# A change to a kernel

A Trainium2 kernel in raw Bass. Each change is traced through the code before it is run; then its result is given, and at the end why.

## The inputs

The reference program's inputs, by name, type and shape:

~~~text
dense_ctx: float32 [1024, 16]
ids: int32 [1024, 39]
tbl_0: float32 [1000, 16]
tbl_1: float32 [10000, 16]
tbl_2: float32 [1000, 16]
tbl_3: float32 [1000, 16]
tbl_4: float32 [100000, 16]
tbl_5: float32 [10000, 16]
tbl_6: float32 [1000, 16]
tbl_7: float32 [1000, 16]
tbl_8: float32 [10000, 16]
tbl_9: float32 [1000, 16]
tbl_10: float32 [100000, 16]
tbl_11: float32 [1000, 16]
tbl_12: float32 [10000, 16]
tbl_13: float32 [10000, 16]
tbl_14: float32 [1000, 16]
tbl_15: float32 [1000000, 16]
tbl_16: float32 [10000, 16]
tbl_17: float32 [10000, 16]
tbl_18: float32 [100000, 16]
tbl_19: float32 [10000, 16]
tbl_20: float32 [1000, 16]
tbl_21: float32 [100000, 16]
tbl_22: float32 [1000000, 16]
tbl_23: float32 [1000000, 16]
tbl_24: float32 [10000, 16]
tbl_25: float32 [1000, 16]
tbl_26: float32 [100000, 16]
tbl_27: float32 [1000, 16]
tbl_28: float32 [1000, 16]
tbl_29: float32 [1000, 16]
tbl_30: float32 [10000, 16]
tbl_31: float32 [1000, 16]
tbl_32: float32 [10000, 16]
tbl_33: float32 [1000, 16]
tbl_34: float32 [10000, 16]
tbl_35: float32 [100000, 16]
tbl_36: float32 [10000, 16]
tbl_37: float32 [1000, 16]
tbl_38: float32 [1000, 16]
W_top1: float32 [400, 512]
b_top1: float32 [512]
W_top2: float32 [512, 256]
b_top2: float32 [256]
W_top3: float32 [256, 1]
L0_rec_f0: float32 [1521, 128]
L0_rec_f1: float32 [4992, 128]
L0_rec_f2: float32 [4992, 128]
~~~

## The kernel

This version passes the check below.

~~~python
from contextlib import ExitStack
import numpy as np
import concourse.bass as bass
from concourse import mybir
F32 = mybir.dt.float32
F32R = mybir.dt.float32r
I32 = mybir.dt.int32
U32 = mybir.dt.uint32
ALU = mybir.AluOpType
ACT = mybir.ActivationFunctionType
AX = mybir.AxisListType
BATCH = 1024
NF = 39
D = 16
M = 128
DENSE = 16
H1, H2 = 512, 256
P = 128
FP = NF + 1
CHUNK_B = P // D
QUAD = 4
COLS = QUAD * P
QUAD_B = QUAD * CHUNK_B
QUADS = BATCH // QUAD_B
TILES = BATCH // P
TILE_QUADS = QUADS // TILES
TILE_CHUNKS = TILE_QUADS * QUAD
CHUNKS = QUADS * QUAD
SHIFTS = (NF + 1) // 2
BLOCK_SHIFTS = 3
BLOCKS = -(-SHIFTS // BLOCK_SHIFTS)
GF = 4
GROUPS = -(-NF // GF)
GROUP_F = [min(GF, NF - GF * j) for j in range(GROUPS)]
POSITIONS = QUAD * GROUPS
DVE_GROUPS = [0, 3, 5, 8]
ACT_GROUPS = [j for j in range(GROUPS) if j not in DVE_GROUPS]
DVE_F = sum(GROUP_F[j] for j in DVE_GROUPS)
ACT_F = sum(GROUP_F[j] for j in ACT_GROUPS)
ADDS = len(ACT_GROUPS) - 2
LAST = len(ACT_GROUPS) - 1
FOLDS = 5
Y_BANKS = 5
assert GROUPS % Y_BANKS == 0 and all(GROUP_F[j] == GF for j in range(GROUPS - 1))
assert ACT_GROUPS[-1] == GROUPS - 1 and GROUP_F[-1] == GF - 1
DVE_PAIRS = [0, 4, 8, 13, 17, 21, 25]
ACT_PAIRS_HI = [1, 5, 9, 14, 18, 22, 26]
DVE_PAIRS_LO = [3, 7, 11, 16, 20, 24, 28]
PE_W0 = [5, 9, 13, 18, 22, 26, 30]
ACT_CUR0_LO, ACT_CUR0_HI = 33, 1
DVE_CUR0_LO, DVE_CROSS0, DVE_CUR0_HI = 34, 38, 2
PE_GRAM = 5
ACT_GRAM = 9
DVE_FOLD = [1, 3, 5, 6, 8]
L2_FEATURES = [range(NF * i // 3, NF * (i + 1) // 3) for i in range(3)]
L2_FEATURES_END = [range(NF * i // 2, NF * (i + 1) // 2) for i in range(2)]
LO = 3 * P
PAIR_SLOTS = 2
SLOTS = 3
FIRST_HALF = 4
GATHERED_AT = 9
EARLY_F = BLOCKS * BLOCK_SHIFTS - 1
def taken(groups, pos):
    c, last = divmod(pos, GROUPS)
    return c * sum(GROUP_F[j] for j in groups) + sum(GROUP_F[j] for j in groups if j <= last)
def build(nc, dense, ids, tables, w_top1, b_top1, w_top2, b_top2, w_top3, w0_pair, w0_twin, f1, f2,
          identity, out):
    scratch = nc.dram_tensor("x0_by_column", [BATCH * D, FP], F32, kind="Internal").ap()
    scratch_tiles = scratch.rearrange("(b d) f -> b (d f)", d=D)
    scratch_chunks = scratch.rearrange("(n p) f -> p n f", p=P)
    rows = NF + BLOCKS * BLOCK_SHIFTS - 1
    scratchT = nc.dram_tensor("x0_by_feature", [rows, BATCH * D], F32, kind="Internal").ap()
    scratchT_samples = scratchT.rearrange("f (b d) -> b f d", d=D)
    with ExitStack() as ctx:
        def sb(name, shape, dt=F32):
            return ctx.enter_context(nc.sbuf_tensor(name, shape, dt))
        def psum(name, shape):
            return ctx.enter_context(nc.psum_tensor(name, shape, F32))
        def sem(name):
            return ctx.enter_context(nc.semaphore(name))
        w1_hi = sb("w1_hi", [P, NF * M], F32R)
        w1_lo = sb("w1_lo", [P, NF * M], F32R)
        w2_sb = sb("w2_sb", [P, NF * M])
        w0_hi = sb("w0_hi", [P, BLOCKS, M], F32R)
        w0_lo = sb("w0_lo", [P, BLOCKS, M], F32R)
        ident = sb("ident", [P, P])
        wt3 = sb("wt3", [P, H2 // P])
        bt1 = sb("bt1", [P, H1 // P])
        bt2 = sb("bt2", [P, H2 // P])
        ids_sb = sb("ids_sb", [P, NF], I32)
        gathered_x = sb("gathered_x", [P, NF, D])
        permuted_x = sb("permuted_x", [P, D, FP])
        x_next = sb("x_next", [P, QUAD, FP])
        x_dve = sb("x_dve", [P, QUAD, FP])
        x_act = sb("x_act", [P, QUAD, FP])
        x_diag = sb("x_diag", [P, 2, QUAD, CHUNK_B * FP])
        x_rep = sb("x_rep", [P, COLS])
        x_shift = sb("x_shift", [P, BLOCKS, COLS])
        pairs = sb("pairs", [P, PAIR_SLOTS, COLS])
        pairs_hi = sb("pairs_hi", [P, SLOTS, COLS], F32R)
        pairs_lo = sb("pairs_lo", [P, SLOTS, COLS], F32R)
        cur0_hi = sb("cur0_hi", [P, COLS], F32R)
        cur0_lo = sb("cur0_lo", [P, COLS], F32R)
        scaled = sb("scaled", [P, 2, len(ACT_GROUPS), GF * M])
        acc = sb("acc", [P, 2, 2 * M])
        fold = sb("fold", [P, 2, 2 * M])
        cur1 = sb("cur1", [P, 2, M])
        gram = sb("gram", [P, FP, 2 * P])
        cross0T = sb("cross0T", [P, BATCH])
        cross1T = sb("cross1T", [P, BATCH])
        cross2T = sb("cross2T", [P, BATCH])
        denseT = sb("denseT", [P, BATCH])
        stage = gram[:, :, :].rearrange("p f b -> p (f b)")
        f1_stage = stage[:, 0:NF * M]
        o = NF * M
        pair_stage = stage[:, o:o + BLOCKS * M].rearrange("p (j m) -> p j m", m=M)
        o += BLOCKS * M
        twin_stage = stage[:, o:o + BLOCKS * M].rearrange("p (j m) -> p j m", m=M)
        dense_sb = scaled[:, 0, 0, 0:TILES * DENSE].rearrange("p (t k) -> p t k", k=DENSE)
        blocks1, blocks2 = H1 // P, H2 // P
        h1T = [x_shift[:, 0:blocks1, :], scaled[:, 0, 0:blocks1, :]]
        h2T = [x_shift[:, blocks1:blocks1 + blocks2, :], scaled[:, 1, 0:blocks2, :]]
        y_sb = [x_shift[0:1, blocks1 + blocks2, :], x_rep[0:1, :]]
        wt1 = gram[:, 0:4 * blocks1, 0:P].rearrange("p (k n) m -> p k n m", n=blocks1)
        wt2 = gram[:, 4 * blocks1:4 * blocks1 + blocks1 * blocks2, 0:P].rearrange(
            "p (k n) m -> p k n m", n=blocks2)
        y_ps = psum("y_ps", [P, Y_BANKS, 512])
        out2_ps = psum("out2_ps", [P, 512])
        cur0_ps = psum("cur0_ps", [P, 512])
        gram_ps = psum("gram_ps", [P, 512])
        h2_ps = [[y_ps[:, 4, :], out2_ps[:, :]], [y_ps[:, 0, :], y_ps[:, 1, :]]]
        result_ps = [cur0_ps[0:1, :], gram_ps[0:1, :]]
        s_ids = sem("s_ids")
        s_gathered_early = sem("s_gathered_early")
        s_gathered = sem("s_gathered")
        s_permuted = sem("s_permuted")
        s_scratch = sem("s_scratch")
        s_scratchT = sem("s_scratchT")
        s_first_quad = sem("s_first_quad")
        s_first_tile = sem("s_first_tile")
        s_x = sem("s_x")
        s_shift0 = sem("s_shift0")
        s_rep = sem("s_rep")
        s_shift1 = sem("s_shift1")
        s_diag = sem("s_diag")
        s_ident_in = sem("s_ident_in")
        s_w0_in = sem("s_w0_in")
        s_f1_in = sem("s_f1_in")
        s_rest_in = sem("s_rest_in")
        s_mlp_w_in = sem("s_mlp_w_in")
        s_dense_in = sem("s_dense_in")
        s_out = sem("s_out")
        s_zero = sem("s_zero")
        s_zeroD = sem("s_zeroD")
        s_w0 = sem("s_w0")
        s_w0_hi = sem("s_w0_hi")
        s_w0_lo = sem("s_w0_lo")
        s_w1_hi = sem("s_w1_hi")
        s_w1_lo = sem("s_w1_lo")
        s_x_act = sem("s_x_act")
        s_x_dve = sem("s_x_dve")
        s_pairs = sem("s_pairs")
        s_pairs_hi = sem("s_pairs_hi")
        s_pairs_lo = sem("s_pairs_lo")
        s_cur0 = sem("s_cur0")
        s_cur0_hi = sem("s_cur0_hi")
        s_cur0_lo = sem("s_cur0_lo")
        s_cross0 = sem("s_cross0")
        s_y = sem("s_y")
        s_acc = sem("s_acc")
        s_scaled = sem("s_scaled")
        s_added = sem("s_added")
        s_fold = sem("s_fold")
        s_gram_ps = sem("s_gram_ps")
        s_gram = sem("s_gram")
        s_out2_ps = sem("s_out2_ps")
        s_mlp_in = sem("s_mlp_in")
        s_dT_ps = sem("s_dT_ps")
        s_h_ps = sem("s_h_ps")
        s_h = sem("s_h")
        block = ctx.enter_context(nc.Block())
        @block.sync
        def _(sp):
            def load_ids(q):
                sp.dma_start(ids_sb[:, :], ids[bass.ds(q * QUAD_B, P), :]).then_inc(s_ids, 16)
            def load_x(q):
                sp.dma_start(x_next[:, :, :],
                             scratch_chunks[:, bass.ds(q * QUAD, QUAD), :]).then_inc(s_x, 16)
            def load_diag(q, par):
                for k in range(CHUNK_B):
                    sp.dma_start(x_diag[k * D:(k + 1) * D, par, :, k * FP:(k + 1) * FP],
                                 scratch_chunks[k * D:(k + 1) * D, bass.ds(q * QUAD, QUAD), :]
                                 ).then_inc(s_diag, 16)
            def load_shift(q, half):
                j0, j1 = (0, FIRST_HALF) if half == 0 else (FIRST_HALF, BLOCKS)
                for s in range(BLOCK_SHIFTS):
                    at = slice(s * NF, (s + 1) * NF)
                    source = bass.AP(tensor=scratchT.tensor, offset=(s + j0 * BLOCK_SHIFTS) * BATCH * D + q * COLS,
                                     ap=[[BATCH * D, NF], [BLOCK_SHIFTS * BATCH * D, j1 - j0], [1, COLS]])
                    sp.dma_start(x_shift[at, j0:j1, :], source).then_inc(s_shift1 if half else s_shift0, 16)
            def load_rep(q):
                for s in range(BLOCK_SHIFTS):
                    sp.dma_start(x_rep[s * NF:(s + 1) * NF, :],
                                 scratchT[0:NF, bass.ds(q * COLS, COLS)]).then_inc(s_rep, 16)
            def load_pair_factors(q, first):
                if not first:
                    sp.wait_ge(s_pairs, BLOCKS * (q - 1) + FIRST_HALF)
                load_shift(q, 0)
                if not first:
                    sp.wait_ge(s_pairs, BLOCKS * q)
                load_rep(q)
                load_shift(q, 1)
            def load_quad(q, half, first, second):
                if not first:
                    sp.wait_ge(s_diag, 16 * CHUNK_B * q)
                    sp.wait_ge(s_x_act, q)
                    sp.wait_ge(s_x_dve, q)
                load_x(q)
                if not (first or second):
                    sp.wait_ge(s_gram_ps, QUAD * (q - 1))
                load_diag(q, half)
            def write_by_feature(q0):
                sp.wait_ge(s_gathered, q0 * (16 * NF // TILE_QUADS) + 16 * (NF - EARLY_F))
                tile_rows = bass.ds(q0 * QUAD_B, P)
                sp.dma_start(scratchT_samples[tile_rows, 0:NF, :], gathered_x[:, :, :]).then_inc(s_scratchT, 16)
                sp.dma_start(scratchT_samples[tile_rows, NF:rows, :],
                             gathered_x[:, 0:EARLY_F, :]).then_inc(s_scratchT, 16)
            def write_first_by_feature():
                sp.wait_ge(s_gathered_early, 16 * EARLY_F)
                for row in (0, NF):
                    sp.dma_start(scratchT_samples[0:P, row:row + EARLY_F, :],
                                 gathered_x[:, 0:EARLY_F, :]).then_inc(s_scratchT, 16)
                sp.wait_ge(s_gathered, 16 * (NF - EARLY_F))
                for b0, b1, landed in ((0, QUAD_B, s_first_quad), (QUAD_B, P, s_first_tile)):
                    sp.dma_start(scratchT_samples[b0:b1, EARLY_F:NF, :],
                                 gathered_x[b0:b1, EARLY_F:NF, :]).then_inc(landed, 16)
            def write_by_column(q0):
                sp.wait_ge(s_permuted, q0 + TILE_QUADS)
                sp.dma_start(scratch_tiles[bass.ds(q0 * QUAD_B, P), :],
                             permuted_x[:, :, :].rearrange("p d f -> p (d f)")).then_inc(s_scratch, 16)
            def tile(q0, last):
                for i in range(TILE_QUADS):
                    q = q0 + i
                    if i == 0:
                        write_by_feature(q0)
                        write_by_column(q0)
                        if not last:
                            load_ids(q0 + TILE_QUADS)
                        sp.wait_ge(s_scratchT, q0 * (32 // TILE_QUADS) + 32)
                        sp.wait_ge(s_scratch, q0 * (16 // TILE_QUADS) + 16)
                    load_pair_factors(q, False)
                    load_quad(q, i % 2, False, False)
            load_ids(0)
            write_first_by_feature()
            sp.wait_ge(s_scratchT, 32)
            sp.wait_ge(s_first_quad, 16)
            sp.wait_ge(s_zeroD, 3)
            load_pair_factors(0, True)
            write_by_column(0)
            load_ids(TILE_QUADS)
            sp.wait_ge(s_scratch, 16)
            load_quad(0, 0, True, False)
            sp.wait_ge(s_first_tile, 16)
            for q in range(1, TILE_QUADS):
                load_pair_factors(q, False)
                load_quad(q, q % 2, False, q == 1)
            with sp.Fori(TILE_QUADS, QUADS - 2 * TILE_QUADS + 1, TILE_QUADS) as q0:
                tile(q0, False)
            tile(QUADS - TILE_QUADS, True)
            for half in range(2):
                sp.wait_ge(s_h, 2 * (blocks1 + blocks2) + half + 1)
                sp.dma_start(out[half * 512:(half + 1) * 512, :].rearrange("b a -> a b"),
                             y_sb[half]).then_inc(s_out, 16)
            sp.wait_ge(s_out, 32)
        @block.gpsimd
        def _(pool):
            def gather(f, landed=s_gathered):
                pool.indirect_dma_start(gathered_x[:, f, :], None, tables[f],
                                        bass.IndirectOffsetOnAxis(ids_sb[:, f:f + 1].bitcast(U32), 0)
                                        ).then_inc(landed, 16)
            def permute():
                pool.tensor_copy(permuted_x[:, :, 0:NF],
                                 gathered_x[:, :, :].rearrange("p f d -> p d f")).then_inc(s_permuted, TILE_QUADS)
            def add_chunk(n, par):
                for k in range(1, LAST):
                    pool.wait_ge(s_scaled, n * ACT_F + taken(ACT_GROUPS, ACT_GROUPS[k]))
                    if k > 1:
                        pool.wait_ge(s_added, n * ADDS + k - 1)
                    pool.tensor_tensor(scaled[:, par, 0, :], scaled[:, par, 0, :], scaled[:, par, k, :],
                                       ALU.add).then_inc(s_added, 1)
            def start_gathers(t, first=False):
                pool.wait_ge(s_ids, 16 * (t + 1))
                if first:
                    pool.wait_ge(s_first_quad, 16)
                    pool.wait_ge(s_first_tile, 16)
                pool.wait_ge(s_scratchT, 32 * t)
            share = [NF * i // TILE_CHUNKS for i in range(TILE_CHUNKS + 1)]
            early = TILE_CHUNKS - GATHERED_AT
            def tile(t, more):
                for c in range(TILE_CHUNKS):
                    if c == GATHERED_AT:
                        pool.wait_ge(s_gathered, 16 * NF * (t + 2) - 16 * EARLY_F)
                        pool.wait_ge(s_scratch, 16 * (t + 1))
                    if c == GATHERED_AT + 1 and more:
                        start_gathers(t + 2)
                    add_chunk(t * TILE_CHUNKS + c, c % 2)
                    if c < GATHERED_AT:
                        i = c + early
                        for f in range(share[i], share[i + 1]):
                            gather(f)
                    if c == GATHERED_AT:
                        permute()
                    if c > GATHERED_AT and more:
                        i = c - GATHERED_AT
                        for f in range(share[i - 1] if i > 1 else 0, share[i] if c < TILE_CHUNKS - 1 else share[early]):
                            gather(f)
            pool.memset(permuted_x[:, :, NF:FP], 1.0).then_inc(s_zero, 1)
            pool.wait_ge(s_ids, 16)
            for f in range(NF):
                gather(f, s_gathered_early if f < EARLY_F else s_gathered)
            pool.wait_ge(s_gathered_early, 16 * EARLY_F)
            pool.wait_ge(s_gathered, 16 * (NF - EARLY_F))
            pool.wait_ge(s_zero, 1)
            permute()
            start_gathers(1, True)
            for f in range(share[early]):
                gather(f)
            with pool.Fori(0, TILES - 2) as t:
                tile(t, True)
            tile(TILES - 2, False)
            with pool.Fori(0, TILE_CHUNKS // 2) as c2:
                for par in range(2):
                    add_chunk((TILES - 1) * TILE_CHUNKS + 2 * c2 + par, par)
        @block.tensor
        def _(pe):
            def layer0(q, j, first):
                pe.wait_ge(s_pairs_lo, BLOCKS * q + j + 1)
                if j == 0 and not first:
                    pe.wait_ge(s_cur0_lo, 2 * q)
                hi, lo = pairs_hi[:, j % SLOTS, :], pairs_lo[:, j % SLOTS, :]
                pe.matmul(cur0_ps[:, :], w0_hi[:, j, :], hi, start=(j == 0), stop=False)
                pe.matmul(cur0_ps[:, :], w0_lo[:, j, :], hi, start=False, stop=False)
                pe.matmul(cur0_ps[:, :], w0_hi[:, j, :], lo, start=False,
                          stop=(j == BLOCKS - 1)).then_inc(s_cur0, 1)
            def gram_chunk(q, c, n, par, first):
                pe.wait_ge(s_fold, FOLDS * (n + 1))
                pe.wait_ge(s_diag, 16 * CHUNK_B * (q + 1))
                if not first:
                    pe.wait_ge(s_gram, n)
                pe.matmul(gram_ps[:, 0:CHUNK_B * FP], cur1[:, c % 2, :],
                          x_diag[:, bass.ds(par, 1), c, :].rearrange("p a n -> p (a n)"),
                          start=True, stop=True).then_inc(s_gram_ps, 1)
            def bank_read(q, pos):
                if pos % GROUPS in DVE_GROUPS:
                    pe.wait_ge(s_acc, q * (QUAD * DVE_F) + taken(DVE_GROUPS, pos))
                else:
                    pe.wait_ge(s_scaled, q * (QUAD * ACT_F) + taken(ACT_GROUPS, pos))
            def group(q, pos, first):
                c, j = divmod(pos, GROUPS)
                w = M * GROUP_F[j]
                if not (first and pos < Y_BANKS):
                    bank_read(q, pos - Y_BANKS)
                if pos == 0:
                    pe.wait_ge(s_cur0_lo, 2 * q + 1)
                if pos == 3 * GROUPS:
                    pe.wait_ge(s_cur0_lo, 2 * q + 2)
                y = y_ps[:, pos % Y_BANKS, 0:w]
                ws = slice(j * GF * M, j * GF * M + w)
                xs = slice(c * P, (c + 1) * P)
                pe.matmul(y, cur0_hi[:, xs], w1_hi[:, ws], start=True, stop=False)
                pe.matmul(y, cur0_hi[:, xs], w1_lo[:, ws], start=False, stop=False)
                pe.matmul(y, cur0_lo[:, xs], w1_hi[:, ws], start=False, stop=True).then_inc(s_y, 1)
            def quad(q, first=False, last=False, t=None, features=()):
                for pos in range(POSITIONS):
                    group(q, pos, first)
                    for k, f in enumerate(features):
                        if pos == POSITIONS * k // len(features):
                            layer2(t, f)
                    if not last:
                        if pos in PE_W0:
                            layer0(q + 1, PE_W0.index(pos), False)
                    c, j = divmod(pos, GROUPS)
                    if j == PE_GRAM and not (first and c < 2):
                        behind = 1 if c < 2 else 0
                        gram_chunk(q - behind, (c - 2) % QUAD, QUAD * q + c - 2, (q - behind) % 2, first and c == 2)
            def layer2(t, f):
                if f == 0:
                    pe.wait_ge(s_gram, TILE_CHUNKS * (t + 1))
                    pe.wait_ge(s_mlp_in, 2 * t + 2)
                mm = pe.matmul(out2_ps[:, 0:P], w2_sb[:, f * M:(f + 1) * M],
                               gram[:, f, bass.ds((t % 2) * P, P)], start=(f == 0), stop=(f == NF - 1))
                if f == NF - 1:
                    mm.then_inc(s_out2_ps, 1)
            pe.wait_ge(s_ident_in, 16)
            pe.wait_ge(s_dense_in, 16)
            for t in range(TILES):
                mm = pe.transpose(y_ps[0:DENSE, t // 4, (t % 4) * P:(t % 4 + 1) * P], dense_sb[:, t, :], ident[:, :])
            mm.then_inc(s_dT_ps, 1)
            pe.wait_ge(s_w0_lo, 1)
            for j in range(BLOCKS):
                layer0(0, j, True)
            pe.wait_ge(s_w1_lo, 1)
            pe.wait_ge(s_mlp_in, 2)
            quad(0, first=True)
            pe.wait_ge(s_rest_in, 16 * 4)
            with pe.Fori(1, TILE_QUADS + 1) as q:
                quad(q)
            with pe.Fori(1, TILES - 1) as t:
                for i in range(TILE_QUADS - 1):
                    quad(t * TILE_QUADS + i + 1, t=t - 1, features=L2_FEATURES[i])
                quad(t * TILE_QUADS + TILE_QUADS)
            for i in range(TILE_QUADS - 2):
                quad(QUADS - TILE_QUADS + i + 1, t=TILES - 2, features=L2_FEATURES_END[i])
            quad(QUADS - 1, last=True)
            def hidden1(half, mb):
                cols = slice(half * 512, half * 512 + 512)
                for k, (src, row, rows) in enumerate(((cross0T, 0, P), (denseT, 3, DENSE), (cross1T, 1, P),
                                                      (cross2T, 2, P))):
                    if half and mb == 0 and k == 2:
                        pe.wait_ge(s_mlp_in, 2 * TILES + 2)
                    mm = pe.matmul(y_ps[:, mb, :], wt1[0:rows, row, mb, :], src[0:rows, cols],
                                   start=(k == 0), stop=(k == 3))
                mm.then_inc(s_h_ps, 1)
            pe.wait_ge(s_mlp_w_in, 16 * (4 + blocks1))
            pe.wait_ge(s_mlp_in, 2 * (TILES - 1) + 2)
            for mb in range(blocks1):
                if mb == blocks1 - 1:
                    for c in (QUAD - 2, QUAD - 1):
                        gram_chunk(QUADS - 1, c, CHUNKS - QUAD + c, (QUADS - 1) % 2, False)
                bank_read(QUADS - 1, POSITIONS - Y_BANKS + mb)
                hidden1(0, mb)
            for f in range(NF):
                layer2(TILES - 1, f)
            for mb in range(blocks1):
                pe.wait_ge(s_h, mb + 1)
                hidden1(1, mb)
            for half in range(2):
                for nb in range(blocks2):
                    pe.wait_ge(s_h, blocks1 * (half + 1))
                    for k in range(blocks1):
                        mm = pe.matmul(h2_ps[half][nb], wt2[:, k, nb, :], h1T[half][:, k, :],
                                       start=(k == 0), stop=(k == blocks1 - 1))
                    mm.then_inc(s_h_ps, 1)
            for half in range(2):
                pe.wait_ge(s_h, 2 * blocks1 + blocks2 * (half + 1))
                for k in range(blocks2):
                    mm = pe.matmul(result_ps[half], wt3[:, k:k + 1], h2T[half][:, k, :],
                                   start=(k == 0), stop=(k == blocks2 - 1))
                mm.then_inc(s_h_ps, 1)
        @block.scalar
        def _(act):
            def cur0_hi_part(q, hi):
                cols = slice(LO, COLS) if hi else slice(0, LO)
                if hi:
                    act.wait_ge(s_cross0, q + 1)
                else:
                    act.wait_ge(s_cur0, BLOCKS * (q + 1))
                act.activation(cur0_hi[:, cols], cur0_ps[:, cols], ACT.Copy).then_inc(s_cur0_hi, 1)
            def pairs_hi_part(q, j, first):
                act.wait_ge(s_pairs, BLOCKS * q + j + 1)
                if not (first and j < SLOTS):
                    act.wait_ge(s_cur0, BLOCKS * q + max(j - SLOTS + 1, 0))
                act.activation(pairs_hi[:, j % SLOTS, :], pairs[:, j % PAIR_SLOTS, :], ACT.Copy).then_inc(s_pairs_hi, 1)
            def copy_gram(n):
                act.wait_ge(s_gram_ps, n + 1)
                at = (n * CHUNK_B) % (2 * P)
                act.activation(gram[:, :, bass.ds(at, CHUNK_B)].rearrange("p f b -> p b f"),
                               gram_ps[:, 0:CHUNK_B * FP].rearrange("p (b f) -> p b f", f=FP),
                               ACT.Copy).then_inc(s_gram, 1)
            def group(q, pos, first):
                c, j = divmod(pos, GROUPS)
                n = QUAD * q + c
                act.wait_ge(s_y, POSITIONS * q + pos + 1)
                if j == ACT_GROUPS[0] and not (first and c < 2):
                    act.wait_ge(s_fold, FOLDS * (n - 1))
                for k in range(GROUP_F[j]):
                    f = GF * j + k
                    act.activation(scaled[:, c % 2, ACT_GROUPS.index(j), k * M:(k + 1) * M],
                                   y_ps[:, pos % Y_BANKS, k * M:(k + 1) * M], ACT.Copy,
                                   scale=x_act[:, c, f:f + 1]).then_inc(s_scaled, 1)
            def quad(q, first=False, last=False):
                if not first:
                    act.wait_ge(s_scaled, QUAD * ACT_F * q)
                act.wait_ge(s_x, 16 * (q + 1))
                act.activation(x_act[:, :, :], x_next[:, :, :], ACT.Copy).then_inc(s_x_act, 1)
                act.wait_ge(s_x_act, q + 1)
                for pos in range(POSITIONS):
                    if pos % GROUPS in ACT_GROUPS:
                        group(q, pos, first)
                    if pos == ACT_CUR0_HI:
                        cur0_hi_part(q, True)
                    if not last:
                        if pos in ACT_PAIRS_HI:
                            pairs_hi_part(q + 1, ACT_PAIRS_HI.index(pos), False)
                        if pos == ACT_CUR0_LO:
                            cur0_hi_part(q + 1, False)
                    c, j = divmod(pos, GROUPS)
                    if j == ACT_GRAM and not (first and c < 2):
                        copy_gram(QUAD * q + c - 2)
            def cross12(t):
                act.wait_ge(s_out2_ps, t + 1)
                act.activation(cross1T[:, bass.ds(t * P, P)], gram[:, NF, bass.ds((t % 2) * P, P)],
                               ACT.Copy).then_inc(s_mlp_in, 1)
                act.activation(cross2T[:, bass.ds(t * P, P)], out2_ps[:, 0:P],
                               ACT.Copy).then_inc(s_mlp_in, 1)
            act.dma_start(ident[:, :], identity).then_inc(s_ident_in, 16)
            act.dma_start(pair_stage, w0_pair.rearrange("j p m -> p j m")).then_inc(s_w0_in, 16)
            act.dma_start(twin_stage, w0_twin.rearrange("j p m -> p j m")).then_inc(s_w0_in, 16)
            act.dma_start(f1_stage.rearrange("g (f m) -> g f m", m=M),
                          f1.rearrange("(f g) m -> g f m", g=M)).then_inc(s_f1_in, 16)
            act.dma_start(dense_sb, dense.rearrange("(t p) k -> p t k", p=P)).then_inc(s_dense_in, 16)
            act.dma_start(w2_sb[:, :].rearrange("g (f m) -> g f m", m=M),
                          f2.rearrange("(f g) m -> g f m", g=M)).then_inc(s_rest_in, 16)
            act.dma_start(wt3[:, :], w_top3.rearrange("(k p) a -> p (k a)", p=P),
                          allow_slow_non_contiguous=True).then_inc(s_rest_in, 16)
            act.dma_start(bt1[:, :], b_top1.rearrange("(k p) -> p k", p=P),
                          allow_slow_non_contiguous=True).then_inc(s_rest_in, 16)
            act.dma_start(bt2[:, :], b_top2.rearrange("(k p) -> p k", p=P),
                          allow_slow_non_contiguous=True).then_inc(s_rest_in, 16)
            act.wait_ge(s_w0, 1)
            act.activation(w0_hi[:, :, :], pair_stage, ACT.Copy).then_inc(s_w0_hi, 1)
            act.wait_ge(s_f1_in, 16)
            act.activation(w1_hi[:, :], f1_stage, ACT.Copy).then_inc(s_w1_hi, 1)
            act.wait_ge(s_dT_ps, 1)
            for i in range(2):
                act.activation(denseT[0:DENSE, i * 512:(i + 1) * 512], y_ps[0:DENSE, i, :],
                               ACT.Copy).then_inc(s_mlp_in, 1)
            for j in range(BLOCKS):
                pairs_hi_part(0, j, True)
            cur0_hi_part(0, False)
            quad(0, first=True)
            with act.Fori(1, TILE_QUADS + 1) as q:
                quad(q)
            with act.Fori(1, TILES - 1) as t:
                with act.Fori(0, TILE_QUADS - 1) as i:
                    quad(t * TILE_QUADS + i + 1)
                cross12(t - 1)
                quad(t * TILE_QUADS + TILE_QUADS)
            with act.Fori(QUADS - TILE_QUADS + 1, QUADS - 1) as q:
                quad(q)
            cross12(TILES - 2)
            act.wait_ge(s_mlp_in, 2 + 2 * (TILES - 1))
            for k in range(4):
                rows = DENSE if k == 3 else P
                act.dma_start(wt1[0:rows, k, :, :], w_top1[k * P:k * P + rows, :].rearrange(
                    "p (n m) -> p n m", m=P)).then_inc(s_mlp_w_in, 16)
            for k in range(blocks1):
                act.dma_start(wt2[:, k, :, :], w_top2[k * P:(k + 1) * P, :].rearrange(
                    "p (n m) -> p n m", m=P)).then_inc(s_mlp_w_in, 16)
            quad(QUADS - 1, last=True)
            def relu(done, to, source, bias):
                act.wait_ge(s_h_ps, done + 1)
                act.activation(to, source, ACT.Relu, bias=bias).then_inc(s_h, 1)
            act.wait_ge(s_rest_in, 16 * 4)
            for mb in range(blocks1):
                if mb == blocks1 - 1:
                    copy_gram(CHUNKS - 2)
                    copy_gram(CHUNKS - 1)
                relu(mb, h1T[0][:, mb, :], y_ps[:, mb, :], bt1[:, mb:mb + 1])
            cross12(TILES - 1)
            for mb in range(blocks1):
                relu(blocks1 + mb, h1T[1][:, mb, :], y_ps[:, mb, :], bt1[:, mb:mb + 1])
            for half in range(2):
                for nb in range(blocks2):
                    relu(2 * blocks1 + half * blocks2 + nb, h2T[half][:, nb, :], h2_ps[half][nb], bt2[:, nb:nb + 1])
            for half in range(2):
                act.wait_ge(s_h_ps, 2 * (blocks1 + blocks2) + half + 1)
                act.activation(y_sb[half], result_ps[half], ACT.Copy).then_inc(s_h, 1)
        @block.vector
        def _(dve):
            def make_pairs(q, j, first):
                if j == 0:
                    dve.wait_ge(s_shift0, 16 * BLOCK_SHIFTS * (q + 1))
                    dve.wait_ge(s_rep, 16 * BLOCK_SHIFTS * (q + 1))
                if j == FIRST_HALF:
                    dve.wait_ge(s_shift1, 16 * BLOCK_SHIFTS * (q + 1))
                if not (first and j < PAIR_SLOTS):
                    dve.wait_ge(s_pairs_lo, BLOCKS * q + max(j - PAIR_SLOTS + 1, 0))
                dve.tensor_tensor(pairs[:, j % PAIR_SLOTS, :], x_shift[:, j, :], x_rep[:, :],
                                  ALU.mult).then_inc(s_pairs, 1)
            def pairs_lo_part(q, j):
                dve.wait_ge(s_pairs_hi, BLOCKS * q + j + 1)
                dve.tensor_tensor(pairs_lo[:, j % SLOTS, :], pairs[:, j % PAIR_SLOTS, :],
                                  pairs_hi[:, j % SLOTS, :].bitcast(F32), ALU.subtract).then_inc(s_pairs_lo, 1)
            def cur0_lo_part(q, hi):
                cols = slice(LO, COLS) if hi else slice(0, LO)
                dve.wait_ge(s_cur0_hi, 2 * q + (2 if hi else 1))
                dve.tensor_tensor(cur0_lo[:, cols], cur0_ps[:, cols], cur0_hi[:, cols].bitcast(F32),
                                  ALU.subtract).then_inc(s_cur0_lo, 1)
            def sum_cross0(q):
                dve.tensor_reduce(cross0T[:, bass.ds(q * QUAD_B, QUAD_B)],
                                  cur0_ps[:, :].rearrange("p (b d) -> p b d", d=D), AX.X, ALU.add).then_inc(s_cross0, 1)
            def group(q, pos, first):
                c, j = divmod(pos, GROUPS)
                if j == 0 and not (first and c < 2):
                    dve.wait_ge(s_fold, FOLDS * (QUAD * q + c - 2) + 1)
                dve.wait_ge(s_y, POSITIONS * q + pos + 1)
                for k in range(GF):
                    f = GF * j + k
                    y = y_ps[:, pos % Y_BANKS, k * M:(k + 1) * M]
                    a = acc[:, c % 2, (k % 2) * M:(k % 2 + 1) * M]
                    x = x_dve[:, c, f:f + 1]
                    if j == 0 and k < 2:
                        dve.tensor_scalar(a, y, x, None, ALU.mult).then_inc(s_acc, 1)
                    else:
                        dve.wait_ge(s_acc, q * (QUAD * DVE_F) + c * DVE_F + taken(DVE_GROUPS, j - 1) + k - 1)
                        dve.scalar_tensor_tensor(out=a, in0=y, scalar=x, in1=a, op0=ALU.mult,
                                                 op1=ALU.add).then_inc(s_acc, 1)
            def fold_chunk(n, par, step, first):
                last_group = scaled[:, par, LAST, :]
                if not (first and n == 0 and step == 0):
                    dve.wait_ge(s_fold, FOLDS * n + step)
                if step == 0:
                    dve.wait_ge(s_scaled, ACT_F * (n + 1))
                    dve.tensor_tensor(fold[:, 0, :], last_group[:, 0:2 * M], acc[:, par, :], ALU.add).then_inc(s_fold, 1)
                if step == 1:
                    dve.wait_ge(s_added, ADDS * (n + 1))
                    dve.tensor_tensor(fold[:, 1, :], scaled[:, par, 0, 0:2 * M], scaled[:, par, 0, 2 * M:4 * M],
                                      ALU.add).then_inc(s_fold, 1)
                if step == 2:
                    dve.tensor_tensor(fold[:, 0, :], fold[:, 0, :], fold[:, 1, :], ALU.add).then_inc(s_fold, 1)
                if step == 3:
                    dve.tensor_tensor(fold[:, 1, 0:M], fold[:, 0, 0:M], fold[:, 0, M:2 * M], ALU.add).then_inc(s_fold, 1)
                if step == 4:
                    if not first:
                        dve.wait_ge(s_gram_ps, n - 1)
                    dve.tensor_tensor(cur1[:, par, :], fold[:, 1, 0:M], last_group[:, 2 * M:3 * M],
                                      ALU.add).then_inc(s_fold, 1)
            def quad(q, first=False, last=False):
                if not first:
                    dve.wait_ge(s_acc, QUAD * DVE_F * q)
                dve.wait_ge(s_x, 16 * (q + 1))
                dve.tensor_copy(x_dve[:, :, :], x_next[:, :, :]).then_inc(s_x_dve, 1)
                dve.wait_ge(s_x_dve, q + 1)
                for pos in range(POSITIONS):
                    if pos % GROUPS in DVE_GROUPS:
                        group(q, pos, first)
                    if pos == DVE_CUR0_HI:
                        cur0_lo_part(q, True)
                    if not last:
                        if pos in DVE_PAIRS:
                            make_pairs(q + 1, DVE_PAIRS.index(pos), False)
                        if pos in DVE_PAIRS_LO:
                            pairs_lo_part(q + 1, DVE_PAIRS_LO.index(pos))
                        if pos == DVE_CUR0_LO:
                            cur0_lo_part(q + 1, False)
                        if pos == DVE_CROSS0:
                            sum_cross0(q + 1)
                    c, j = divmod(pos, GROUPS)
                    if j in DVE_FOLD and not (first and c == 0):
                        fold_chunk(QUAD * q + c - 1, (c - 1) % 2, DVE_FOLD.index(j), first and c < 3)
            dve.memset(x_rep[:, :], 0.0).then_inc(s_zeroD, 1)
            dve.memset(x_shift[:, :, :], 0.0).then_inc(s_zeroD, 1)
            dve.memset(x_diag[:, :, :, :], 0.0).then_inc(s_zeroD, 1)
            dve.wait_ge(s_w0_in, 32)
            dve.tensor_tensor(pair_stage, pair_stage, twin_stage, ALU.add).then_inc(s_w0, 1)
            dve.wait_ge(s_w0_hi, 1)
            dve.tensor_tensor(w0_lo[:, :, :], pair_stage, w0_hi[:, :, :].bitcast(F32), ALU.subtract).then_inc(s_w0_lo, 1)
            dve.wait_ge(s_w1_hi, 1)
            dve.tensor_tensor(w1_lo[:, :], f1_stage, w1_hi[:, :].bitcast(F32), ALU.subtract).then_inc(s_w1_lo, 1)
            for j in range(BLOCKS):
                make_pairs(0, j, True)
                if j:
                    pairs_lo_part(0, j - 1)
            pairs_lo_part(0, BLOCKS - 1)
            cur0_lo_part(0, False)
            sum_cross0(0)
            quad(0, first=True)
            with dve.Fori(1, QUADS - 1) as q:
                quad(q)
            quad(QUADS - 1, last=True)
            for step in range(FOLDS):
                fold_chunk(CHUNKS - 1, (CHUNKS - 1) % 2, step, False)
def kernel(**inputs):
    import concourse.bacc as bacc
    from concourse.bass_utils import run_bass_kernel_spmd
    nc = bacc.Bacc("TRN2", target_bir_lowering=False, num_devices=1)
    arrays = {}
    def arg(name, a):
        a = np.ascontiguousarray(a)
        arrays[f"in_{name}"] = a
        return nc.dram_tensor(f"in_{name}", a.shape, mybir.dt.from_np(a.dtype), kind="ExternalInput").ap()
    f0 = np.asarray(inputs["L0_rec_f0"]).reshape(NF, NF, M)
    w0_pair = np.zeros((BLOCKS, P, M), f0.dtype)
    w0_twin = np.zeros((BLOCKS, P, M), f0.dtype)
    for s in range(SHIFTS):
        j, r = divmod(s, BLOCK_SHIFTS)
        for f in range(NF):
            g = (f + s) % NF
            row = r * NF + f
            w0_pair[j, row] = f0[f, g]
            if s:
                w0_twin[j, row] = f0[g, f]
    args = dict(
        dense=arg("dense", inputs["dense_ctx"]),
        ids=arg("ids", inputs["ids"]),
        tables=[arg(f"tbl_{f}", inputs[f"tbl_{f}"]) for f in range(NF)],
        w_top1=arg("w_top1", inputs["W_top1"]),
        b_top1=arg("b_top1", inputs["b_top1"]),
        w_top2=arg("w_top2", inputs["W_top2"]),
        b_top2=arg("b_top2", inputs["b_top2"]),
        w_top3=arg("w_top3", inputs["W_top3"]),
        w0_pair=arg("w0_pair", w0_pair),
        w0_twin=arg("w0_twin", w0_twin),
        f1=arg("f1", inputs["L0_rec_f1"]),
        f2=arg("f2", inputs["L0_rec_f2"]),
        identity=arg("identity", np.eye(P, dtype=np.float32)),
    )
    out = nc.dram_tensor("out_y", (BATCH, 1), F32, kind="ExternalOutput").ap()
    build(nc, out=out, **args)
    r = run_bass_kernel_spmd(nc, [arrays], core_ids=[0])
    return r.results[0]["out_y"]
~~~

## The check

Each version is built for the chip and then run in the instruction-level simulator with its race detector on. The run must end, and the outputs must be finite and agree with the reference within bounds. A version can fail by a data race, a semaphore race, a deadlock, NaN or inf, wrong values, a read of memory that it has not written, or a refusal by the build. The simulator fills memory that was never written with NaN and refuses most reads of bytes that still belong to an earlier tile.

## Change 1, to the kernel above

~~~diff
--- before.py
+++ after.py
@@ -52,8 +52,9 @@
 PE_GRAM = 5
 ACT_GRAM = 9
 DVE_FOLD = [1, 3, 5, 6, 8]
-L2_FEATURES = [range(NF * i // 3, NF * (i + 1) // 3) for i in range(3)]
-L2_FEATURES_END = [range(NF * i // 2, NF * (i + 1) // 2) for i in range(2)]
+L2_SHARES, L2_SHARES_END = [11, 11, 11, 6], [15, 15, 9]
+L2_SPAN = 20
+ACT_CROSS12 = 24
 LO = 3 * P
 PAIR_SLOTS = 2
 SLOTS = 3
@@ -63,6 +64,8 @@
 def taken(groups, pos):
     c, last = divmod(pos, GROUPS)
     return c * sum(GROUP_F[j] for j in groups) + sum(GROUP_F[j] for j in groups if j <= last)
+def shares(sizes):
+    return [range(sum(sizes[:i]), sum(sizes[:i + 1])) for i in range(len(sizes))]
 def build(nc, dense, ids, tables, w_top1, b_top1, w_top2, b_top2, w_top3, w0_pair, w0_twin, f1, f2,
           identity, out):
     scratch = nc.dram_tensor("x0_by_column", [BATCH * D, FP], F32, kind="Internal").ap()
@@ -370,11 +373,11 @@
                 pe.matmul(y, cur0_hi[:, xs], w1_hi[:, ws], start=True, stop=False)
                 pe.matmul(y, cur0_hi[:, xs], w1_lo[:, ws], start=False, stop=False)
                 pe.matmul(y, cur0_lo[:, xs], w1_hi[:, ws], start=False, stop=True).then_inc(s_y, 1)
-            def quad(q, first=False, last=False, t=None, features=()):
+            def quad(q, first=False, last=False, t=None, features=(), span=POSITIONS):
                 for pos in range(POSITIONS):
                     group(q, pos, first)
                     for k, f in enumerate(features):
-                        if pos == POSITIONS * k // len(features):
+                        if pos == span * k // len(features):
                             layer2(t, f)
                     if not last:
                         if pos in PE_W0:
@@ -406,12 +409,13 @@
             with pe.Fori(1, TILE_QUADS + 1) as q:
                 quad(q)
             with pe.Fori(1, TILES - 1) as t:
-                for i in range(TILE_QUADS - 1):
-                    quad(t * TILE_QUADS + i + 1, t=t - 1, features=L2_FEATURES[i])
-                quad(t * TILE_QUADS + TILE_QUADS)
-            for i in range(TILE_QUADS - 2):
-                quad(QUADS - TILE_QUADS + i + 1, t=TILES - 2, features=L2_FEATURES_END[i])
-            quad(QUADS - 1, last=True)
+                for i, features in enumerate(shares(L2_SHARES)):
+                    quad(t * TILE_QUADS + i + 1, t=t - 1, features=features,
+                         span=L2_SPAN if i == TILE_QUADS - 1 else POSITIONS)
+            for i, features in enumerate(shares(L2_SHARES_END)):
+                at_end = i == TILE_QUADS - 2
+                quad(QUADS - TILE_QUADS + i + 1, last=at_end, t=TILES - 2, features=features,
+                     span=L2_SPAN if at_end else POSITIONS)
             def hidden1(half, mb):
                 cols = slice(half * 512, half * 512 + 512)
                 for k, (src, row, rows) in enumerate(((cross0T, 0, P), (denseT, 3, DENSE), (cross1T, 1, P),
@@ -478,7 +482,7 @@
                     act.activation(scaled[:, c % 2, ACT_GROUPS.index(j), k * M:(k + 1) * M],
                                    y_ps[:, pos % Y_BANKS, k * M:(k + 1) * M], ACT.Copy,
                                    scale=x_act[:, c, f:f + 1]).then_inc(s_scaled, 1)
-            def quad(q, first=False, last=False):
+            def quad(q, first=False, last=False, t=None):
                 if not first:
                     act.wait_ge(s_scaled, QUAD * ACT_F * q)
                 act.wait_ge(s_x, 16 * (q + 1))
@@ -495,6 +499,10 @@
                         if pos == ACT_CUR0_LO:
                             cur0_hi_part(q + 1, False)
                     c, j = divmod(pos, GROUPS)
+                    if pos == ACT_CROSS12 and t is not None:
+                        cross12(t)
+                        if last:
+                            load_mlp_weights()
                     if j == ACT_GRAM and not (first and c < 2):
                         copy_gram(QUAD * q + c - 2)
             def cross12(t):
@@ -503,6 +511,15 @@
                                ACT.Copy).then_inc(s_mlp_in, 1)
                 act.activation(cross2T[:, bass.ds(t * P, P)], out2_ps[:, 0:P],
                                ACT.Copy).then_inc(s_mlp_in, 1)
+            def load_mlp_weights():
+                act.wait_ge(s_mlp_in, 2 + 2 * (TILES - 1))
+                for k in range(4):
+                    rows = DENSE if k == 3 else P
+                    act.dma_start(wt1[0:rows, k, :, :], w_top1[k * P:k * P + rows, :].rearrange(
+                        "p (n m) -> p n m", m=P)).then_inc(s_mlp_w_in, 16)
+                for k in range(blocks1):
+                    act.dma_start(wt2[:, k, :, :], w_top2[k * P:(k + 1) * P, :].rearrange(
+                        "p (n m) -> p n m", m=P)).then_inc(s_mlp_w_in, 16)
             act.dma_start(ident[:, :], identity).then_inc(s_ident_in, 16)
             act.dma_start(pair_stage, w0_pair.rearrange("j p m -> p j m")).then_inc(s_w0_in, 16)
             act.dma_start(twin_stage, w0_twin.rearrange("j p m -> p j m")).then_inc(s_w0_in, 16)
@@ -534,20 +551,10 @@
             with act.Fori(1, TILES - 1) as t:
                 with act.Fori(0, TILE_QUADS - 1) as i:
                     quad(t * TILE_QUADS + i + 1)
-                cross12(t - 1)
-                quad(t * TILE_QUADS + TILE_QUADS)
+                quad(t * TILE_QUADS + TILE_QUADS, t=t - 1)
             with act.Fori(QUADS - TILE_QUADS + 1, QUADS - 1) as q:
                 quad(q)
-            cross12(TILES - 2)
-            act.wait_ge(s_mlp_in, 2 + 2 * (TILES - 1))
-            for k in range(4):
-                rows = DENSE if k == 3 else P
-                act.dma_start(wt1[0:rows, k, :, :], w_top1[k * P:k * P + rows, :].rearrange(
-                    "p (n m) -> p n m", m=P)).then_inc(s_mlp_w_in, 16)
-            for k in range(blocks1):
-                act.dma_start(wt2[:, k, :, :], w_top2[k * P:(k + 1) * P, :].rearrange(
-                    "p (n m) -> p n m", m=P)).then_inc(s_mlp_w_in, 16)
-            quad(QUADS - 1, last=True)
+            quad(QUADS - 1, last=True, t=TILES - 2)
             def relu(done, to, source, bias):
                 act.wait_ge(s_h_ps, done + 1)
                 act.activation(to, source, ACT.Relu, bias=bias).then_inc(s_h, 1)
~~~

### Trace

1. Hunks in order.
- Constants: `L2_SHARES` [11,11,11,6], `L2_SHARES_END` [15,15,9], `L2_SPAN` 20 and `ACT_CROSS12` 24 replace the feature ranges.
- `shares()` turns sizes into ranges.
- PE `quad` gains `span`, which places `layer2` (reads gram and w2_sb, writes out2_ps).
- The PE loops spread tile t's features over four quads, or three at the end, with the last quad now carrying some.
- ACT `quad` gains `t`. `cross12(t)` (reads gram and out2_ps, writes cross1T and cross2T, increments s_mlp_in) runs after pos 24, and with `last` so does `load_mlp_weights`.
- `load_mlp_weights` is the moved DMA block, with its wait.
- The ACT loops lose the standalone `cross12` calls.

2. Sizes. QUADS=32, TILES=8, TILE_QUADS=4, TILE_CHUNKS=16, POSITIONS=40, BLOCKS=7. Both 11+11+11+6 and 15+15+9 give 39=NF. Each feature is issued once, f=0 first and f=38 last. `start=(f == 0)` and `stop=(f == NF - 1)` therefore bracket one group in out2_ps, and nothing else writes that bank before the MLP.

3. Positions. Six features with span 20 sit at 0,3,6,10,13,16. Nine sit at 0,2,4,6,8,11,13,15,17. The full spans with 11 or 15 features end at 36 or 37. All are below 40, so none is skipped.

4. PE trips. For t'=1, quads 5,6,7,8 process tile 0; for t'=6, quads 25..28 process tile 5; the end quads 29,30,31 process tile 6. Quad 31 has `last=True`, so its layer0 is skipped as before. Tile 7 stays after the first hidden half.

5. Does layer2 start with its data? Tile t starts in quad 4t+5 and waits `s_gram` >= 16(t+1). Chunk 16t+15 is copied by ACT in quad 4t+4, c=1, pos 19. The out2_ps reuse wait is `s_mlp_in` >= 2t+2, met by cross12(t-1) in ACT quad 4t+4 at pos 24. That lies before quad 4t+5 and needs only earlier PE work.

6. Can `cross12` at pos 24 deadlock? It waits s_out2_ps >= t+1, raised by PE at pos 16 (17 in quad 31). PE reaches pos 17 with `bank_read(q, 12)`, which ACT has already passed. At pos 29 PE needs ACT's pos 24 group, issued ahead of `cross12`. No cycle appears.

7. Does the late layer2 read gram bytes while they are overwritten? Tile t and tile t+2 share a half. In quad 4t+8 the copies are chunk 16t+30 at pos 9, chunk 16t+31 at pos 19 (both tile t+1, the other half) and chunk 16t+32 at pos 29. Only the last enters tile t's half. ACT has by then passed `act.wait_ge(s_out2_ps, t + 1)` at pos 24, set by the final layer2 matmul. The PE reads are finished, so PE against ACT is ordered.

8. ACT against itself on the same bytes remains. `cross12` reads `gram[:, NF, bass.ds((t % 2) * P, P)]`. `copy_gram(16t+32)` writes `gram[:, :, bass.ds(at, CHUNK_B)]` for all FP=40 features, including f=39, at the first 8 columns of that half. For t=0, q=8, n=32: at=256%256=0, so the bytes overlap. What shows the read complete before the write?
- `cross12`'s own completion increments s_mlp_in; ACT does not wait on it in this quad.
- ACT's later groups at 26, 27, 29 wait s_y 27, 28, 30 (within the quad). The PE groups behind them wait on the readers of 21, 22 and 24, all issued before `cross12`.
- `pairs_hi_part(q+1, 6)` at 26 waits s_pairs and s_cur0. Those depend on PE's pos 18 and on pairs_hi up to ACT pos 22.
- `copy_gram` waits s_gram_ps >= 33. That matmul waits s_fold for chunk 32 (scaled through pos 9), s_diag, and s_gram >= 32 (ACT pos 19).
None of these passes through an ACT instruction at or after `cross12`.

9. Was the pair ordered before? `cross12(t - 1)` preceded `quad`, whose x_act copy increments s_x_act after it, and ACT then executed `act.wait_ge(s_x_act, q + 1)`. An in-order ACT completion behind `cross12` was thus observed before pos 29. Moving the call past that wait removes this edge.

10. Does same-engine order suffice? The Trainium skill's PSUM page calls the ScalarE queue strict FIFO, but the VectorE page measures a ScalarE same-engine read-after-write going stale without a semaphore. For write-after-read the Trainium skill does not say. The kernel spends waits on exactly this pattern: `act.wait_ge(s_scaled, QUAD * ACT_F * q)` before x_act, `dve.wait_ge(s_acc, ...)` before x_dve, and the s_fold wait before acc is restarted. These guard an engine's write against its own reads. A detector built on semaphore edges would report step 8's pair. On the data, thirteen-odd activations lie between, so values would most likely be right.

11. Final quad. `cross12(6)` is followed by `act.wait_ge(s_mlp_in, 2 + 2 * (TILES - 1))` = 16, its own completion. The weight DMAs fill gram features 0..23, columns 0..127, which is tile 6's half. Later copies, chunks 124 onward, write columns 128 and up. PE waits `s_mlp_w_in` >= 16*8 before use. Here both the ACT read and the PE reads are closed.

12. Operands and names. `cross12` and `load_mlp_weights` are defined before any `quad` call executes. `t - 1` is the same register expression formerly given to `cross12`. The instruction forms are unchanged and no space is added. cross1T and cross2T columns for tile 6 arrive before PE's `hidden1(1, 0)`, which waits s_mlp_in >= 18.

13. Weighing. Values, counts, deadlock and cross-engine gram reuse all close. What stays open is ACT's read of gram feature 39 against `copy_gram` five positions later, first in quad 8, with no semaphore edge since the x_act wait is now earlier. The forecast is a race report on gram. The doubt is whether the detector accepts ScalarE's queue order for a write after a read; if it does, the version passes.

Verdict before the run: it fails with a data race (chance of passing: 40 in 100).

### Result

The version failed with a data race.

~~~text
RaceCondition: Single-core race (core 0)
WRITE(gram) without proper synchronization with prior op READ(gram) which is Activation instruction #936, but this WRITE is only synchronized with Activation instructions through #935.
Prior Instruction I-5778 : ACT Activation out=[dt.float32@cross1T_set:R[Activation_tmp_5776][[1024, 128], [1, 128]]] in=[dt.float32@gram_set:R[Activation_tmp_5770][[10240, 128], [1, 128]], 0, 1, 0] func=ActivationFunctionType.Copy  update:S[s_mlp_in]++1
Current Instruction I-5816 : ACT Activation out=[dt.float32@gram_set:R[Activation_tmp_5814][[10240, 128], [1, 8], [256, 40]]] in=[dt.float32@gram_ps_set:[[512, 128], [1, 320]], 0, 1, 0] func=ActivationFunctionType.Copy  update:S[s_gram]++1
~~~

## Trying a fix

Step 8 found it: Activation #936, I-5778, is `cross12`'s read of `gram` for `cross1T`; I-5816 is the `copy_gram` write of eight columns, synchronized only through #935. ACT must observe the `s_mlp_in` increments of `cross12` before that copy; waiting at the copy keeps the position of `cross12`.

~~~diff
--- before.py
+++ after.py
@@ -505,4 +505,6 @@
                             load_mlp_weights()
                     if j == ACT_GRAM and not (first and c < 2):
+                        if t is not None and c == 2:
+                            act.wait_ge(s_mlp_in, 2 * t + 4)
                         copy_gram(QUAD * q + c - 2)
             def cross12(t):
~~~

`s_mlp_in` starts with two `denseT` increments and gains two per tile, so `2 * t + 4` counts both copies of `cross12(t)`, issued five positions earlier on ACT. No other engine is needed, hence no new cycle; the next increments come after the wait. In quad 31 it repeats the wait for 16. Later copies follow the same wait. The remaining risk is a second race hidden by this one, but the PE and DMA reuses of `gram` appear ordered. Chance of passing: 91 in 100.

The patched version passed the check.

The run confirms that waiting on `s_mlp_in` before `copy_gram` orders the `gram` read and uncovers no second race; the patched version was not run on a chip. The patch cures the fault and keeps the change. It waits slightly more than needed: 2t+3 would cover the read of feature 39, and in quad 31 the wait repeats that of `load_mlp_weights`. The same wait could also stand right after `cross12`, and a wait for the increment of any ACT activation issued between that read and the copy would serve as well, so the increments of `cross12` are not the only ones that ACT could observe.

## Why change 1 failed

The rule that decides the case comes from the message: queue order alone does not synchronise an ACT write with an earlier ACT read. Before the change, the `s_x_act` wait on an ACT copy issued after the read supplied that proof.

On a chip harm is unlikely, since the Trainium skill's PSUM page calls the ScalarE queue strict FIFO and 13 activations lie between the two.

The trace in hindsight. The forecast was right. Steps 8 and 9 decided it, and both hold. The newest ACT work that step 8 finds covered, the pos 24 group, agrees with the limit that the message gives. Step 10's count of 13 also recounts: 1 for `cross2T`, 4+1 at pos 26, 4 at pos 27 and 3 at pos 29. Step 7 is incomplete: quad 4t+8 also copies chunk 16t+33 at pos 39, so that copy enters tile t's half too and the pos 29 copy is not the only one. This leaves the forecast unchanged, because pos 39 comes after the same `s_out2_ps` wait. The result settles the open doubt of steps 10 and 13: the detector does not accept ScalarE queue order for a write after a read.

To carry over. When an activation's read is moved later in ACT's stream, past a wait that proved ACT's earlier work complete, look for another wait or an explicit drain that proves the read complete before ACT's next write to the same bytes; this checker does not accept ACT's queue order alone.
